# A change to a kernel

A Trainium2 kernel in raw Bass. Each change is traced through the code before it is run; then its result is given, and at the end why.

## The inputs

The reference program's inputs, by name, type and shape:

~~~text
x: float32 [1, 2048, 256]
ctx_1024: float32 [1, 1601, 256]
L0_attn_gamma: float32 [256]
L0_attn_beta: float32 [256]
L0_attn_W_in: float32 [256, 1024]
L0_attn_conv_w: float32 [512, 4]
L0_attn_conv_b: float32 [512]
L0_attn_W_x: float32 [512, 48]
L0_attn_W_dt: float32 [16, 512]
L0_attn_b_dt: float32 [512]
L0_attn_A_log: float32 [512, 16]
L0_attn_D_skip: float32 [512]
L0_attn_W_out: float32 [512, 256]
L0_xattn_W_out: float32 [256, 256]
L0_ffn_router_W: float32 [256, 8]
L0_ffn_router_b: float32 [8]
L0_ffn_ln_g: float32 [8, 256]
L0_ffn_ln_b: float32 [8, 256]
L0_ffn_W1: float32 [8, 256, 1024]
L0_ffn_b1: float32 [8, 1024]
L0_ffn_W2: float32 [8, 1024, 256]
L0_ffn_b2: float32 [8, 256]
L1_attn_wq: float32 [256, 256]
L1_attn_bq: float32 [256]
L1_attn_wk: float32 [256, 256]
L1_attn_bk: float32 [256]
L1_attn_wv: float32 [256, 256]
L1_attn_bv: float32 [256]
L1_attn_wo: float32 [256, 256]
L1_attn_bo: float32 [256]
L1_attn_rel_emb: float32 [80, 16]
L1_attn_grep_w: float32 [8, 16]
L1_attn_grep_b: float32 [8]
L1_attn_grep_a: float32 [1, 16, 1, 1]
L1_xattn_w_q: float32 [256, 256]
L1_xattn_w_k: float32 [256, 256]
L1_xattn_w_v: float32 [256, 256]
L1_xattn_w_o: float32 [256, 256]
L1_ffn_Wg: float32 [8, 256]
L1_ffn_W1: float32 [8, 512, 256]
L1_ffn_W2: float32 [8, 256, 512]
L1_ffn_W3: float32 [8, 512, 256]
~~~

## The kernel

This version passes the check below. Parts that the changes do not touch are left out, as marked.

~~~python
from contextlib import ExitStack, contextmanager
import concourse.bass as bass
# ... lines 3 to 8 stand in the diff
ALU = mybir.AluOpType
ACT = mybir.ActivationFunctionType
AX_X = mybir.AxisListType.X
P = 128
S = 2048
D = 256
DB = D // P
TILES = S // P
GT = 4
GS = GT * P
GROUPS = S // GS
EPS = 1e-5
@contextmanager
def semaphores(nc, name):
    taken = []
    def sem(n):
        taken.append(nc.alloc_semaphore(f"{name}_{n}"))
        return taken[-1]
    yield sem
    nc.clear_and_free_semaphores(taken)
    nc.all_engine_barrier()
def make_identity(nc, keep):
    zeroed = keep.enter_context(nc.semaphore("ident_zeroed"))
# ... lines 32 to 45 left out
def tile_stats(nc, constants, X, t):
    def tile(a):
        return a[:, bass.ds(t, 1), :].rearrange("p a b -> p (a b)")
    return nc.vector.bn_stats(tile(constants[3]), tile(X))
def normalise(nc, name, X, xT, constants, to=None, affine=None, affine_loaded=None, arrived=None, out=None):
    ident, _, eps, stats = constants
    to = X if to is None else to
    BY_ACT = 1
    BY_DVE = GT - BY_ACT
    with ExitStack() as ctx:
        def sb(n, shape, dt=F32):
            return ctx.enter_context(nc.sbuf_tensor(f"{name}_{n}", shape, dt))
        sem = ctx.enter_context(semaphores(nc, name))
        turned = [ctx.enter_context(nc.psum_tensor(f"{name}_turned{g}", [P, DB, GS], F32)) for g in range(GROUPS if xT is not None else 0)]
# ... lines 60 to 63 left out
        turned_ready, kept_by_act, kept_by_dve, stored = sem("turned_ready"), sem("kept_by_act"), sem("kept_by_dve"), sem("stored")
        def keep(activation, g, b):
            where = xT[:, b, g * GS:(g + 1) * GS]
            if activation:
                if affine is None:
                    return nc.scalar.activation(where, turned[g][:, b, :], ACT.Identity)
                return nc.scalar.activation(where, turned[g][:, b, :], ACT.Identity, bias=affine[1][:, b:b + 1], scale=affine[0][:, b:b + 1])
            if affine is None:
                return nc.vector.tensor_copy(where, turned[g][:, b, :])
            return nc.vector.tensor_scalar(where, turned[g][:, b, :], affine[0][:, b:b + 1], affine[1][:, b:b + 1], ALU.mult, ALU.add)
        with nc.Block() as block:
            @block.vector
            def _(dve):
# ... lines 77 to 83 left out
                nc.vector.tensor_tensor(diff[:], stats[:, :, 1], stats[:, :, 4], ALU.subtract).then_inc(small, 1)
# ... lines 85 to 99 left out
                for g in range(GROUPS + 2):
                    if g < GROUPS:
                        for t in range(g * GT + BY_ACT, (g + 1) * GT):
                            nc.vector.tensor_scalar(to[:, t, :], X[:, t, :], rstd[:, t:t + 1], shift[:, t:t + 1],
                                                    ALU.mult, ALU.add).then_inc(normed_by_dve, 1)
                    if g >= 2 and xT is not None:
                        dve.wait_ge(turned_ready, (g - 1) * DB)
                        keep(False, g - 2, DB - 1).then_inc(kept_by_dve, 1)
                dve.wait_ge(normed_by_dve, BY_DVE * GROUPS)
                if xT is not None:
                    dve.wait_ge(kept_by_dve, GROUPS)
            @block.scalar
            def _(act):
                act.wait_ge(small, 6)
                nc.scalar.activation(root[:], var[:], ACT.Sqrt, bias=eps[:]).then_inc(root_ready, 1)
# ... lines 115 to 117 left out
                for g in range(GROUPS + 1):
                    if g < GROUPS:
                        for t in range(g * GT, g * GT + BY_ACT):
                            nc.scalar.activation(to[:, t, :], X[:, t, :], ACT.Identity, bias=shift[:, t:t + 1],
                                                 scale=rstd[:, t:t + 1]).then_inc(normed_by_act, 1)
                    if g >= 1 and xT is not None:
                        for b in range(DB - 1):
                            act.wait_ge(turned_ready, (g - 1) * DB + b + 1)
                            keep(True, g - 1, b).then_inc(kept_by_act, 1)
                act.wait_ge(normed_by_act, BY_ACT * GROUPS)
                if xT is not None:
                    act.wait_ge(kept_by_act, (DB - 1) * GROUPS)
            if out is not None:
                @block.sync
                def _(sp):
                    for g in range(GROUPS):
                        sp.wait_ge(normed_by_act, (g + 1) * BY_ACT)
                        sp.wait_ge(normed_by_dve, (g + 1) * BY_DVE)
                        sp.dma_start(out[:, g * GT:(g + 1) * GT, :], to[:, g * GT:(g + 1) * GT, :]).then_inc(stored, 16)
                    sp.wait_ge(stored, GROUPS * 16)
            if xT is None:
                return
            @block.tensor
            def _(pe):
                for g in range(GROUPS):
                    pe.wait_ge(normed_by_act, (g + 1) * BY_ACT)
                    pe.wait_ge(normed_by_dve, (g + 1) * BY_DVE)
                    for b in range(DB):
                        for t in range(GT):
                            last = nc.tensor.transpose(turned[g][:, b, t * P:(t + 1) * P], to[:, g * GT + t, b * P:(b + 1) * P], ident[:])
                        last.then_inc(turned_ready, 1)
def state_space(nc, X, xT, constants, w, x_arrived):
    ident = constants[0]
    DI = w["W_out"].shape[1] * P
# ... lines 152 to 158 left out
    with ExitStack() as outer:
# ... lines 160 to 184 left out
        with ExitStack() as ctx:
            def sb(n, shape, dt_=F32):
                return ctx.enter_context(nc.sbuf_tensor(f"mamba_{n}", shape, dt_))
            loads, w_arrived = loads_ahead(nc, ctx, "mamba_first", {"w_in": w["W_in"][:, :, 0:DI], "w_x": w["W_x"], "w_dt": w["W_dt"]})
            w_in, w_x, w_dt = loads["w_in"], loads["w_x"], loads["w_dt"]
            normed = x[:].rearrange("p m s -> p (m s)")[:, 0:TILES * D].rearrange("p (t d) -> p t d", d=D)
            normalise(nc, "mamba_norm", X, xT, constants, to=normed, affine=(gamma, beta),
# ... lines 192 to 199 left out
            with nc.Block() as block:
# ... lines 201 to 206 left out
                def _(pe):
                    pe.wait_ge(*w_arrived)
                    for m in range(IB):
# ... lines 210 to 212 left out
                        for g in range(GROUPS):
                            for b in range(DB):
                                last = nc.tensor.matmul(ps[:, half + g, :], w_in[:, b, m * P:(m + 1) * P], xT[:, b, g * GS:(g + 1) * GS],
# ... lines 216 to 236 left out
                def _(act):
                    act.wait_ge(params, PARAMS * 16)
                    for m in range(IB + 1):
                        if m < IB:
                            act.wait_ge(inner_ps, m + 1)
                            nc.scalar.activation(inner[:, m, TAPS - 1:], ps[:, 4 * (m % 2):4 * (m % 2) + 4, :].rearrange("p a b -> p (a b)"),
                                                 ACT.Identity).then_inc(inner_kept, 1)
                        if m:
                            act.wait_ge(convolved, m)
                            nc.scalar.activation(x[:, m - 1, :], dt[:, m - 1, :], ACT.Silu, bias=conv_b[:, m - 1:m]).then_inc(x_ready, 1)
                    act.wait_ge(small_ps, 1)
                    for g in range(GROUPS):
                        nc.scalar.activation(small[:, g * GS:(g + 1) * GS], ps[0:RANK + 2 * NS, g, :], ACT.Identity).then_inc(small_kept, 1)
                    for m in range(IB):
                        half = 4 * ((m + 1) % 2)
                        act.wait_ge(positive, m + 1)
                        nc.scalar.activation(dt[:, m, :], ps[:, half:half + 4, :].rearrange("p a b -> p (a b)"), ACT.Abs,
                                             bias=b_dt[:, m:m + 1]).then_inc(magnitude, 1)
                        act.wait_ge(magnitude, m + 1)
                        nc.scalar.activation(dt[:, m, :], dt[:, m, :], ACT.Exp, scale=-1.0).then_inc(a_ready, 1)
                    nc.scalar.activation(rate[:], a_log[:], ACT.Exp).then_inc(rate_ready, 1)
                    for m in range(IB):
                        act.wait_ge(a_ready, m + 1)
                        nc.scalar.activation(dt[:, m, :], dt[:, m, :], ACT.Ln, bias=1.0).then_inc(logged, 1)
# ... lines 261 to 288 left out
        with ExitStack() as ctx:
            def sb(n, shape, dt_=F32):
                return ctx.enter_context(nc.sbuf_tensor(f"mamba_{n}", shape, dt_))
# ... lines 292 to 312 left out
            with nc.Block() as block:
                @block.sync
                def _(sp):
                    def load(c, state_no, h):
                        cols = slice(c * C, (c + 1) * C)
                        sp.dma_start(b_all[h][:], spread_dram[bass.ds(state_no, 1), cols].broadcast_to([P, C])).then_inc(b_loaded[h], 16)
                        sp.dma_start(c_all[h][:], spread_dram[bass.ds(state_no + NS, 1), cols].broadcast_to([P, C])).then_inc(c_loaded[h], 16)
# ... lines 320 to 347 left out
                def _(act):
                    for c in range(CHUNKS):
                        def body(state_no, h, i):
                            for m in range(IB):
                                act.wait_ge(state_ready, state_no * IB + (c * PER + m + 1 + NB - ND))
                                nc.scalar.activation(decay[m % ND][:], dt[:, m, c * C:(c + 1) * C], ACT.Exp,
                                                     scale=rate[:, m, bass.ds(state_no, 1)]).then_inc(decay_ready, 1)
                        states(act, c, body)
                        for m in range(IB):
                            act.wait_ge(summed, (c + 1) * PER - IB + m + 1 + NB)
                            nc.scalar.activation(y[:, m, c * C:(c + 1) * C], y_ps[:, m, :], ACT.Identity).then_inc(y_kept, 1)
                    act.wait_ge(y_kept, CHUNKS * IB)
                @block.vector
                def _(dve):
# ... lines 362 to 364 left out
                    for c in range(CHUNKS):
                        def body(state_no, h, i):
# ... lines 367 to 369 left out
                            def scan(m):
# ... lines 371 to 375 left out
                                nc.vector.tensor_tensor_scan(state[m][:], decay[m % ND][:], drive[m % ND][:],
                                                             carry[:, bass.ds(state_no, 1), m], ALU.mult, ALU.add).then_inc(state_ready, 1)
# ... lines 378 to 390 left out
                def _(pool):
                    pool.sem_inc(read_ready, NB)
                    pool.sem_inc(carried, NB)
                    for c in range(CHUNKS):
                        def body(state_no, h, i):
                            pool.wait_ge(c_loaded[h], i * 16 + (c * (NS // 2) * 16 + 16))
                            for m in range(IB):
                                pool.wait_ge(state_ready, state_no * IB + (c * PER + m + 1 + NB))
                                if c == 0:
                                    nc.gpsimd.tensor_copy(carry[:, bass.ds(state_no, 1), m], state[m][:, C - 1:C]).then_inc(carried, 1)
# ... lines 401 to 403 left out
        with ExitStack() as ctx:
            def sb(n, shape, dt_=F32):
                return ctx.enter_context(nc.sbuf_tensor(f"mamba_{n}", shape, dt_))
# ... lines 407 to 413 left out
            with nc.Block() as block:
                @block.tensor
                def _(pe):
                    pe.wait_ge(wide_loaded, 32)
                    pe.sem_inc(gate_ready, 2)
                    with pe.Fori(0, GROUPS // 2) as i:
                        for h in range(2):
                            g = i * 2 + h
                            for m in range(IB):
                                pe.wait_ge(gate_kept, g * IB + (m + 1))
                                for b in range(DB):
                                    last = nc.tensor.matmul(gate_ps[m % 2][:], w_gate[:, b, m * P:(m + 1) * P], xT[:, b, bass.ds(g * GS, GS)],
# ... lines 426 to 445 left out
                def _(dve):
                    dve.sem_inc(gated_ready, 2)
                    with dve.Fori(0, GROUPS // 2) as i:
                        for h in range(2):
                            g = i * 2 + h
                            for m in range(IB):
                                dve.wait_ge(gate_kept, g * IB + (m + 1 + 2))
                                nc.vector.tensor_tensor(gated[h][:, m, :], y[:, m, bass.ds(g * GS, GS)], gate[m % 2][:], ALU.mult).then_inc(gated_ready, 1)
                        for h in range(2):
                            g = i * 2 + h
                            dve.wait_ge(out_ready, g + 1)
                            x_g = X[:, bass.ds(g * GT, GT), :].rearrange("p a b -> p (a b)")
                            nc.vector.scalar_tensor_tensor(out=x_g, in0=x_g, scalar=2.0, in1=out_ps[h][:].rearrange("p a b -> p (a b)"),
                                                           op0=ALU.mult, op1=ALU.add).then_inc(X_ready, 1)
                            dve.wait_ge(X_ready, g + 1)
                            for t in range(GT):
                                tile_stats(nc, constants, X, g * GT + t).then_inc(stats_left, 1)
                    dve.wait_ge(stats_left, TILES)
def attend_context(nc, X, xT, ident, w, w_arrived, ahead):
    constants, ident = ident, ident[0]
    SCALE = float(D // 16) ** -0.5
    keysT, wo = w["contextT"], w["w_outT"]
    K = keysT.shape[-1]
    KT = -(-K // P)
# ... lines 470 to 486 stand in the diff
        share = [sb(f"share{h}", [P, 1]) for h in range(2)]
        scores = ctx.enter_context(nc.psum_tensor("ctx_scores", [P, 4 * 512], F32))
        turned = [ctx.enter_context(nc.psum_tensor(f"ctx_turned{h}", [P, CT, P], F32)) for h in range(2)]
# ... lines 490 to 498 stand in the diff
                    step(i * 2 + h, h, True)
            step(TILES - 2, 0, True)
            step(TILES - 1, 1, False)
        with nc.Block() as block:
            @block.sync
            def _(sp):
                for to, what, arrived in ahead:
# ... lines 506 to 546 stand in the diff
                    pe.wait_ge(probs_ready, k + 1)
                    turn(k, h, 0)
                    turn(k, h, 1)
                    if more:
                        score(k + 1, 1 - h, 0)
                    turn(k, h, 2)
                    turn(k, h, 3)
                    if more:
                        score(k + 1, 1 - h, 1)
                    for c in range(NC):
                        mix(k, h, c)
                pe.wait_ge(*w_arrived)
                for v in range(0, KT, VT):
                    if v:
                        pe.wait_ge(values_kept, 1)
                    for kt in range(v, min(v + VT, KT)):
                        for b in range(DB):
                            last = nc.tensor.matmul(scores[0:sizes[kt], (kt - v) * D:(kt - v + 1) * D],
                                                    keysT[:, b, kt * P:kt * P + sizes[kt]], wo[:, b, :],
# ... lines 566 to 588 stand in the diff
                    nc.vector.reciprocal(share[h][:], total[h][:]).then_inc(share_ready, 1)
                    dve.wait_ge(share_ready, k + 1)
                    dve.wait_ge(mixed_ready, k + 1)
                    x = X[:, bass.ds(k, 1), :].rearrange("p a b -> p (a b)")
                    nc.vector.scalar_tensor_tensor(out=x, in0=mixed[h][:, 0:D], scalar=share[h][:], in1=x,
# ... lines 594 to 622 stand in the diff
                steps(act, step)
def route_tiles(w):
    return 2 * S // P + w["router_b"].shape[0] - 1
def route_ahead(nc, keep, w):
    E, FF, NT = w["router_b"].shape[0], w["W1"].shape[-1], route_tiles(w)
    W1 = keep.enter_context(nc.sbuf_tensor("route_W1", [P, E * DB, FF], F32))
    zero = keep.enter_context(nc.sbuf_tensor("route_zero", [P, D], F32))
    slots = nc.dram_tensor("route_slots", [NT * P, D], F32).ap()
    rw = keep.enter_context(nc.sbuf_tensor("route_rw", [P, DB, E], F32))
    rb = keep.enter_context(nc.sbuf_tensor("route_rb", [E, 1], F32))
    W1_loaded = keep.enter_context(nc.semaphore("route_W1_loaded"))
    router_loaded = keep.enter_context(nc.semaphore("route_router_loaded"))
    slots_zeroed = keep.enter_context(nc.semaphore("route_slots_zeroed"))
    zero_ready = keep.enter_context(nc.semaphore("route_zero_ready"))
    with nc.Block() as block:
        @block.gpsimd
        def _(pool):
            nc.gpsimd.memset(zero[:], 0.0).then_inc(zero_ready, 1)
            pool.wait_ge(zero_ready, 1)
    ahead = [(rw[:], w["router_W"], router_loaded), (rb[:], w["router_b"], router_loaded),
             (W1[:].rearrange("p (e b) f -> p e b f", e=E), w["W1"], W1_loaded),
             (slots.rearrange("(p j) d -> p j d", p=P), zero[:].unsqueeze(1).broadcast_to([P, NT, D]), slots_zeroed)]
    return (W1, rw, rb, slots, W1_loaded, router_loaded, slots_zeroed), ahead
HEADS = 16
W = D // HEADS
PARTS = 3
def heads_ahead(nc, context):
    K = context.shape[-1]
    k_dram = nc.dram_tensor("heads_k", [PARTS, D, K], BF16).ap()
    v_dram = nc.dram_tensor("heads_v", [P, -(-K // P), D], F32).ap()
    return k_dram, v_dram
def route_to_two(nc, X, xT, ident, w, kept, heads, context, w_kT, w_vT):
    constants = ident
    ident, _, eps, stats = constants
# ... lines 657 to 662 left out
    hat = xT[:].rearrange("p b s -> p (b s)").rearrange("p (t d) -> p t d", d=D)
    answers = nc.dram_tensor("route_answers", [NT * P, D], F32).ap()
    bias_dram = nc.dram_tensor("route_bias", [E, 3, FF + D], BF16).ap()
    with ExitStack() as outer:
# ... lines 667 to 675 left out
        with ExitStack() as ctx:
            def sb(n, shape, dt=F32):
                return ctx.enter_context(nc.sbuf_tensor(f"route_{n}", shape, dt))
# ... lines 679 to 687 left out
            before = sb("before", [P, P], BF16)
# ... lines 689 to 700 left out
            turned = ctx.enter_context(nc.psum_tensor("route_turned", [P, TILES, E], F32))
            prefix = ctx.enter_context(nc.psum_tensor("route_prefix", [P, TILES, E], F32))
            count = ctx.enter_context(nc.psum_tensor("route_count", [P, 512], F32))
            small_loaded, logits_ready, logitsT_kept, turned_ready = sem("small_loaded"), sem("logits_ready"), sem("logitsT_kept"), sem("turned_ready")
# ... lines 705 to 708 left out
            with nc.Block() as block:
# ... lines 710 to 720 left out
                def _(pe):
                    pe.wait_ge(router_loaded, 32)
                    for c in range(4):
                        for b in range(DB):
                            last = nc.tensor.matmul(logit_ps[:, c, :], rw[:, b, :], xT[:, b, c * 512:(c + 1) * 512],
# ... lines 726 to 728 left out
                    for t in range(TILES):
                        last = nc.tensor.transpose(turned[:, t, :], logitsT[:, t * P:(t + 1) * P], ident[0:E, 0:E])
                    last.then_inc(turned_ready, 1)
# ... lines 732 to 742 left out
                def _(pool):
# ... lines 744 to 755 left out
                    G.tensor_tensor(left[:], b12[:], parts[:, 0, :], ALU.subtract).then_inc(parts_ready, 1)
# ... lines 757 to 759 left out
                    G.tensor_tensor(b12[:], left[:], parts[:, 1, :], ALU.subtract).then_inc(parts_ready, 1)
# ... lines 761 to 763 left out
                def _(act):
                    act.wait_ge(var_ready, 1)
                    nc.scalar.activation(root[:], var[:], ACT.Sqrt, bias=eps[:]).then_inc(root_ready, 1)
                    act.wait_ge(logits_ready, 1)
                    act.wait_ge(router_loaded, 32)
                    nc.scalar.activation(logitsT[:].rearrange("p (a b) -> p a b", a=4), logit_ps[:], ACT.Identity,
                                         bias=rb[:]).then_inc(logitsT_kept, 1)
                    act.wait_ge(shift_ready, 1)
                    for t in range(TILES):
                        nc.scalar.activation(hat[:, t, :], X[:, t, :], ACT.Identity, bias=shift[:, t:t + 1], scale=rstd[:, t:t + 1]).then_inc(hat_ready, 1)
                    act.wait_ge(gap_ready, 1)
                    nc.scalar.activation(egap[:], gap[:], ACT.Exp).then_inc(egap_ready, 1)
                    act.wait_ge(hat_ready, TILES)
                @block.vector
                def _(dve):
# ... lines 779 to 788 left out
                    link(V.tensor_tensor(slot1[:], stats[:, :, 1], stats[:, :, 4], ALU.subtract))
# ... lines 790 to 796 left out
                    dve.wait_ge(turned_ready, 1)
                    link(V.tensor_copy(logits[:], turned[:]))
                    dve.wait_ge(iotas, 5)
                    def pick(which, values, top):
                        link(V.tensor_reduce(top[:], values[:], AX_X, ALU.max))
                        link(V.tensor_tensor(hit[:], values[:], top[:].unsqueeze(2).broadcast_to(TE), ALU.is_equal))
# ... lines 803 to 811 left out
                    V.tensor_tensor(gap[:], runner[:], best[:], ALU.subtract).then_inc(gap_ready, 1)
# ... lines 813 to 823 left out
                    link(V.tensor_tensor(base[:], upto[:], tiles_of[:], ALU.subtract))
                    link(V.tensor_scalar(base[:], base[:], float(P), None, ALU.mult))
                    link(V.tensor_tensor(slot[:], prefix[:], base[:].unsqueeze(1).broadcast_to(TE), ALU.add))
                    for n, which in enumerate((first, second)):
# ... lines 828 to 835 left out
        with ExitStack() as ctx:
            def sb(n, shape, dt=F32):
                return ctx.enter_context(nc.sbuf_tensor(f"route_{n}", shape, dt))
# ... lines 839 to 853 left out
            scattered, turned_ready, rowsT_ready = sem("scattered"), sem("turned_rows"), sem("rowsT_ready")
# ... lines 855 to 867 left out
            def expert_of(eng, k):
                return eng.value_load(expert[0:1, bass.ds(k, 1)], min_val=0, max_val=E - 1)
            with nc.Block() as block:
                @block.gpsimd
                def _(pool):
                    nc.gpsimd.memset(ones3[:], 1.0).then_inc(ones_ready, 1)
                    pool.wait_ge(slots_zeroed, 16)
                    for t in range(TILES):
                        for n in range(2):
                            nc.gpsimd.indirect_dma_start(slots, bass.IndirectOffsetOnAxis(ap=position[:, n, t:t + 1], axis=0),
                                                         hat[:, t, :], None).then_inc(scattered, 16)
                @block.sync
                def _(sp):
                    def load_rows(k, h):
                        sp.dma_start(rows[h][:], slots[bass.ds(k * P, P), :]).then_inc(rows_loaded[h], 16)
                    def load_b1(k, h):
                        e = expert_of(sp, k)
                        sp.dma_start(b1[h][:], bias_dram[bass.ds(e, 1), :, 0:FF].rearrange("a b c -> (a b) c")).then_inc(b1_loaded[h], 16)
                    def load_b2(k, h):
                        e = expert_of(sp, k)
                        sp.dma_start(b2[h][:], bias_dram[bass.ds(e, 1), :, FF:FF + D].rearrange("a b c -> (a b) c")).then_inc(b2_loaded[h], 16)
                    def step(k, j, h, follow):
                        if follow >= 2:
                            sp.wait_ge(turned_ready, k + 1)
# ... lines 892 to 895 left out
                        sp.dma_start(answers[bass.ds(k * P, P), :], answer[h][:]).then_inc(stored[h], 16)
# ... lines 897 to 907 left out
                def _(pe):
                    def turn(j, h):
# ... lines 910 to 912 left out
                        last.then_inc(turned_ready, 1)
                    def first_product(k, j, h, half):
# ... lines 915 to 918 left out
                        n = slice(half * 512, half * 512 + 512)
                        nc.tensor.matmul(hidden_ps[h][:, n], ones3[:], b1[h][:, n], start=True, stop=False)
                        for b in range(DB):
                            last = nc.tensor.matmul(hidden_ps[h][:, n], rowsT[h][:, b, :],
                                                    W1[:, bass.ds(e * DB + b, 1), n].rearrange("p a b -> p (a b)"), start=False, stop=(b == DB - 1))
                        if half == 1:
                            last.then_inc(product_ready, 1)
                    def second_product(k, j, h):
# ... lines 927 to 930 left out
                        for f in range(FB):
                            if f % (FB // 2) == 0:
                                pe.wait_ge(hiddenT_kept, k * 2 + (2 * f // FB + 1))
                            last = nc.tensor.matmul(answer_ps[:, 0:D], hiddenT[:, f, :],
                                                    W2[:, bass.ds(e * FB + f, 1), :].rearrange("p a b -> p (a b)"), start=False, stop=(f == FB - 1))
# ... lines 936 to 958 left out
                def _(act):
                    def scale_rows(k, h):
                        e = expert_of(act, k)
                        act.wait_ge(turned_ready, k + 1)
                        for b in range(DB):
                            nc.scalar.activation(rowsT[h][:, b, :], turned_ps[:, b * P:(b + 1) * P], ACT.Identity,
                                                 bias=ln_b[:, bass.ds(e, 1), b], scale=ln_g[:, bass.ds(e, 1), b]).then_inc(rowsT_ready, 1)
# ... lines 966 to 968 left out
                    def step(k, j, h, follow):
# ... lines 970 to 975 left out
                        nc.scalar.activation(answer[h][:], answer_ps[:, 0:D], ACT.Identity).then_inc(answer_kept, 1)
# ... lines 977 to 984 left out
                def _(dve):
                    def step(k, j, h, follow):
                        for half in range(2):
                            dve.wait_ge(hiddenT_ready, k * 2 + (half + 1))
                            f = slice(half * FB // 2, (half + 1) * FB // 2)
                            nc.vector.tensor_copy(hiddenT[:, f, :], hiddenT_ps[:, f, :]).then_inc(hiddenT_kept, 1)
                    steps(dve, step)
        with ExitStack() as ctx:
# ... lines 993 to 998 left out
            K = context.shape[-1]
            KT = -(-K // P)
            ksize = [min(P, K - P * k) for k in range(KT)]
            keysT = W2[:].rearrange("p a b -> p (a b)")[:, 0:DB * K].rearrange("p (b k) -> p b k", b=DB)
            values = ctx.enter_context(nc.sbuf_tensor("combine_values", [P, KT, D], F32))
# ... lines 1004 to 1012 left out
            units = [(o, c, min(512, K - c)) for o in range(DB) for c in range(0, K, 512)]
            N = len(units)
            with nc.Block() as block:
                @block.sync
                def _(sp):
                    for to, what in ((keysT, context), (wk[:], w_kT), (wv[:], w_vT)):
                        sp.dma_start(to, what).then_inc(loaded, 16)
                    for n, (o, c, size) in enumerate(units):
# ... lines 1021 to 1023 left out
                    sp.wait_ge(value_kept, KT)
                    sp.dma_start(v_dram[:, 0:KT - 1, :], values[:, 0:KT - 1, :]).then_inc(values_stored, 16)
                    sp.dma_start(v_dram[0:ksize[-1], KT - 1, :], values[0:ksize[-1], KT - 1, :]).then_inc(values_stored, 16)
# ... lines 1027 to 1030 left out
                def _(pool):
                    for t in range(TILES):
                        for n in range(2):
                            nc.gpsimd.indirect_dma_start(got[:, 2 * t + n, :], None, answers,
                                                         bass.IndirectOffsetOnAxis(ap=position[:, n, t:t + 1], axis=0)).then_inc(fetched[t // GT], 16)
                @block.tensor
                def _(pe):
                    pe.wait_ge(loaded, 48)
                    for n in range(max(N, KT)):
# ... lines 1040 to 1055 left out
                def _(act):
                    for n in range(max(N + 1, KT)):
                        if n < N:
# ... lines 1059 to 1062 left out
                            nc.scalar.activation(parts[n % B][:, 0, 0:size], product[n % B][:, 0:size], ACT.Identity).then_inc(part1, 1)
                        if n < KT:
                            act.wait_ge(value_ready, n + 1)
                            nc.scalar.activation(values[0:ksize[n], n, :], value_ps[n % 2][0:ksize[n], 0:D], ACT.Identity).then_inc(value_kept, 1)
                        if 1 <= n <= N:
                            size = units[n - 1][2]
                            act.wait_ge(rest1, n)
                            nc.scalar.activation(parts[(n - 1) % B][:, 1, 0:size], rest[(n - 1) % B][:, 0:size], ACT.Identity).then_inc(part2, 1)
                    act.wait_ge(value_kept, KT)
                @block.vector
                def _(dve):
                    def cut(n):
                        if n < N:
                            size = units[n][2]
                            dve.wait_ge(part1, n + 1)
                            nc.vector.tensor_tensor(rest[n % B][:, 0:size], product[n % B][:, 0:size], parts[n % B][:, 0, 0:size],
                                                    ALU.subtract).then_inc(rest1, 1)
                        if n:
                            size = units[n - 1][2]
                            dve.wait_ge(part2, n)
                            nc.vector.tensor_tensor(parts[(n - 1) % B][:, 2, 0:size], rest[(n - 1) % B][:, 0:size],
                                                    parts[(n - 1) % B][:, 1, 0:size], ALU.subtract).then_inc(part3, 1)
# ... lines 1085 to 1108 left out
def self_attention_of_one(nc, X, xT, ident, w, w_arrived):
    constants, ident = ident, ident[0]
    H = 2
    with ExitStack() as ctx:
        def sb(n, shape, dt=F32):
            return ctx.enter_context(nc.sbuf_tensor(f"one_{n}", shape, dt))
        sem = ctx.enter_context(semaphores(nc, "one"))
# ... lines 1116 to 1124 left out
        with nc.Block() as block:
            @block.tensor
            def _(pe):
                pe.wait_ge(*w_arrived)
# ... lines 1129 to 1155 left out
            def _(dve):
                dve.wait_ge(*w_arrived)
# ... lines 1158 to 1173 left out
            def _(act):
                act.wait_ge(both_ready, 1)
                nc.scalar.activation(both[:].rearrange("p i o -> p (i o)"), product[0][:, 0, :], ACT.Identity).then_inc(both_kept, 1)
                with act.Fori(0, GROUPS // H) as i:
                    for h in range(H):
                        act.wait_ge(rows_ready, i * H + (h + 1))
                        nc.scalar.activation(X[:, bass.ds((i * H + h) * GT, GT), :], rows[h][:], ACT.Identity).then_inc(rows_kept, 1)
                act.wait_ge(rows_kept, GROUPS)
def attend_heads(nc, X, xT, ident, heads, w_qT, w_oT, K):
    constants, ident = ident, ident[0]
    SCALE = float(W) ** -0.5
    KT = -(-K // P)
# ... lines 1186 to 1188 left out
    ALL = ROWS + PARTS
    QUAD = 4
# ... lines 1191 to 1196 left out
    with ExitStack() as outer:
# ... lines 1198 to 1207 left out
        keys = [[keep(f"k{h}_{j}", [ALL, K], BF16) for j in range(QUAD)] for h in range(2)]
        values = keep("values", [P, KT, D])
# ... lines 1210 to 1213 left out
        def load_queries(sp, quad, h):
            for j in range(QUAD):
                for r, (a, _) in enumerate(PAIRS):
                    sp.dma_start(queries[h][j][r * W:(r + 1) * W, :],
                                 q_dram[a, bass.ds((quad * QUAD + j) * W, W), :]).then_inc(stack_loaded[h], 16)
        def load_keys(sp, quad, h):
            for j in range(QUAD):
                for r, (_, b) in enumerate(PAIRS):
                    sp.dma_start(keys[h][j][r * W:(r + 1) * W, :],
                                 k_dram[b, bass.ds((quad * QUAD + j) * W, W), :]).then_inc(stack_loaded[h], 16)
        with ExitStack() as ctx:
            def sb(n, shape, dt=F32):
                return ctx.enter_context(nc.sbuf_tensor(f"heads_{n}", shape, dt))
# ... lines 1227 to 1238 left out
            with nc.Block() as block:
                @block.sync
                def _(sp):
# ... lines 1242 to 1252 left out
                    sp.dma_start(values[:, 0:KT - 1, :], v_dram[:, 0:KT - 1, :]).then_inc(values_loaded, 16)
                    sp.dma_start(values[0:ksize[-1], KT - 1, :], v_dram[0:ksize[-1], KT - 1, :]).then_inc(values_loaded, 16)
# ... lines 1255 to 1257 left out
                def _(pool):
# ... lines 1259 to 1269 left out
                    for h in range(2):
                        for j in range(QUAD):
                            nc.gpsimd.memset(keys[h][j][ROWS:ALL, :], 1.0).then_inc(ones_made, 1)
# ... lines 1273 to 1289 left out
                def _(act):
                    for n in range(N + 1):
                        if n < N:
# ... lines 1293 to 1295 left out
                            nc.scalar.activation(parts[n % B][:, 0, :], product[n % B][:], ACT.Identity).then_inc(part1, 1)
                        if n:
                            act.wait_ge(rest1, n)
                            nc.scalar.activation(parts[(n - 1) % B][:, 1, :], rest[(n - 1) % B][:], ACT.Identity).then_inc(part2, 1)
                @block.vector
                def _(dve):
                    for n in range(N + 1):
                        if n < N:
                            dve.wait_ge(part1, n + 1)
                            nc.vector.tensor_tensor(rest[n % B][:], product[n % B][:], parts[n % B][:, 0, :], ALU.subtract).then_inc(rest1, 1)
                        if n:
                            dve.wait_ge(part2, n)
                            nc.vector.tensor_tensor(parts[(n - 1) % B][:, 2, :], rest[(n - 1) % B][:], parts[(n - 1) % B][:, 1, :],
                                                    ALU.subtract).then_inc(part3, 1)
        with ExitStack() as ctx:
            def sb(n, shape, dt=F32):
                return ctx.enter_context(nc.sbuf_tensor(f"heads_{n}", shape, dt))
            sem = ctx.enter_context(semaphores(nc, "heads"))
            probs = [sb(f"probs{h}", [P, QUAD, 512]) for h in range(2)]
            mixed = sb("mixed", [P, 512])
# ... lines 1316 to 1322 left out
            scores = [ctx.enter_context(nc.psum_tensor(f"heads_scores{p}", [P, 2, 512], F32)) for p in range(2)]
# ... lines 1324 to 1328 left out
            quad_done, values_ready, values_free, scores_ready, probs_ready, probs_free = (
                sem(n) for n in ("quad_done", "values_ready", "values_free", "scores_ready", "probs_ready", "probs_free"))
# ... lines 1331 to 1370 left out
            with nc.Block() as block:
# ... lines 1372 to 1409 left out
                def _(pool):
                    def copy_values(quad, h):
                        for k0, k1, r in ((0, KT - 1, P), (KT - 1, KT, ksize[-1])):
                            nc.gpsimd.tensor_copy(quad_values[h][0:r, k0:k1, :, 0:W],
                                                  values[0:r, k0:k1, :].rearrange("p k (a w) -> p k a w", w=W)[:, :, bass.ds(quad * QUAD, QUAD), :]).then_inc(
# ... lines 1415 to 1421 left out
                    pool.wait_ge(values_ready, 2 * QUADS)
                @block.tensor
                def _(pe):
# ... lines 1425 to 1447 left out
                    with pe.Fori(0, QUADS // 2) as i:
                        for h in range(2):
                            quad = i * 2 + h
                            n = len(first)
                            for step in order:
                                if step[0] == "score":
# ... lines 1454 to 1460 left out
                                    pe.wait_ge(probs_ready, quad * (2 * U) + (2 * u + p + 1))
# ... lines 1462 to 1469 left out
                                elif step[0] == "mix":
# ... lines 1471 to 1475 left out
                                    if u == 0 and p == 0:
                                        pe.wait_ge(values_ready, quad * 2 + 2)
                                    pe.wait_ge(probs_ready, quad * (2 * U) + (2 * u + p + 1 + 2))
# ... lines 1479 to 1493 left out
                                elif step[0] != "keep":
                                    ahead, kind, g, at, c = step
# ... lines 1496 to 1503 left out
                def _(act):
                    act.sem_inc(probs_ready, 2)
                    act.wait_ge(ones_made, 1)
                    with act.Fori(0, QUADS) as quad:
                        for u, (g, k) in enumerate(units):
# ... lines 1509 to 1511 left out
                            for p in range(2):
                                act.wait_ge(scores_ready, quad * (2 * U) + (2 * u + p + 1))
                                nc.scalar.activation(probs[u % 2][0:m, 2 * p:2 * p + 2, c:512], scores[p][0:m, :, c:512], ACT.Exp,
                                                     scale=SCALE).then_inc(probs_ready, 1)
                @block.vector
                def _(dve):
                    V = nc.vector
                    def piece(n, g, at, c, groups_before):
# ... lines 1520 to 1527 left out
                        if at == (QUAD - 1, GT - 1) and c == g:
# ... lines 1529 to 1534 left out
                            V.tensor_tensor(most_rest[:], most[:], most_parts[:, 0, :], ALU.subtract).then_inc(chained, 1)
# ... lines 1536 to 1544 left out
                    with dve.Fori(0, QUADS // 2) as i:
                        for h in range(2):
                            quad = i * 2 + h
                            n = len(first)
                            cut = len([p for p in first if p[0] == "max" and p[2] == (QUAD - 1, GT - 1) and p[3] == p[1]])
                            for step in order:
# ... lines 1551 to 1566 left out
                                elif step[0] in (0, 1):
                                    ahead, kind, g, at, c = step
# ... lines 1569 to 1573 left out
        with ExitStack() as ctx:
            attendedT = [ctx.enter_context(nc.sbuf_tensor(f"heads_attendedT{h}", [P, DB, P], F32)) for h in range(2)]
            turned = [ctx.enter_context(nc.psum_tensor(f"heads_attended_ps{h}", [P, 512], F32)) for h in range(2)]
            out_ps = [ctx.enter_context(nc.psum_tensor(f"heads_out_ps{h}", [P, 512], F32)) for h in range(2)]
            turned_ready, turned_kept, out_ready, added, stats_left = (
# ... lines 1579 to 1613 left out
def experts_choose(nc, X, xT, ident, w, rows_back):
# ... lines 1615 to 1626 left out
    with ExitStack() as outer:
# ... lines 1628 to 1632 left out
        with ExitStack() as ctx:
            def sb(n, shape, dt=F32):
                return ctx.enter_context(nc.sbuf_tensor(f"choice_{n}", shape, dt))
# ... lines 1636 to 1638 left out
            scores = sb("scores", [P, S])
# ... lines 1640 to 1648 left out
            n_above, wanted, top, negtop, total, share = (sb(n, [P, 1]) for n in ("n_above", "wanted", "top", "negtop", "total", "share"))
# ... lines 1650 to 1662 left out
            turned = [ctx.enter_context(nc.psum_tensor(f"choice_turned{h}", [P, 4, P], F32)) for h in range(2)]
# ... lines 1664 to 1666 left out
            rank_ready, turned_ready, turned_kept, hot_ready, hot_used, shares_ready = (
# ... lines 1668 to 1806 left out
            def sb(n, shape, dt=F32):
                return ctx.enter_context(nc.sbuf_tensor(f"choice_{n}", shape, dt))
# ... lines 1809 to 1940 left out
def program(nc, a, out):
    def weights(layer, *names):
        return {n: a[f"{layer}_{n}"] for n in names}
    with ExitStack() as keep:
        X = keep.enter_context(nc.sbuf_tensor("X", [P, TILES, D], F32))
        xT = keep.enter_context(nc.sbuf_tensor("xT", [P, DB, S], F32))
# ... lines 1947 to 2031 left out
~~~

## The check

Each version is built for the chip and then run in the instruction-level simulator with its race detector on. The run must end, and the outputs must be finite and agree with the reference within bounds. A version can fail by a data race, a semaphore race, a deadlock, NaN or inf, wrong values, a read of memory that it has not written, or a refusal by the build. The simulator fills memory that was never written with NaN and refuses most reads of bytes that still belong to an earlier tile.

## Change 1, to the kernel above

~~~diff
--- before.py
+++ after.py
@@ -3,6 +3,7 @@
 import numpy as np
 from concourse import mybir
 F32 = mybir.dt.float32
+F32R = mybir.dt.float32r
 BF16 = mybir.dt.bfloat16
 I32 = mybir.dt.int32
 U32 = mybir.dt.uint32
@@ -470,17 +471,18 @@
     sizes = [min(P, K - P * k) for k in range(KT)]
     CT = 4
     chunks = [range(c, min(c + CT, KT)) for c in range(0, KT, CT)]
-    BY_ACT = [c for c in range(len(chunks)) if c % 2 == 0]
-    BY_DVE = [c for c in range(len(chunks)) if c % 2]
+    PRODUCTS = [(0, 0), (0, 1), (1, 0)]
     VT = 8
     with ExitStack() as ctx:
         def sb(n, shape, dt=F32):
             return ctx.enter_context(nc.sbuf_tensor(f"ctx_{n}", shape, dt))
         sem = ctx.enter_context(semaphores(nc, "ctx"))
-        values = sb("values", [P, KT, D])
-        query = [sb(f"query{h}", [P, DB, P]) for h in range(2)]
+        KE = K + K % 2
+        keys = [sb(f"keys_{part}", [P, DB, KE], F32R) for part in ("high", "low")]
+        values = [sb(f"values_{part}", [P, KT, D], F32R) for part in ("high", "low")]
+        query = [[sb(f"query{h}_{part}", [P, DB, P], F32R) for part in ("high", "low")] for h in range(2)]
         probs = [sb(f"probs{h}", [P, K]) for h in range(2)]
-        probsT = [sb(f"probsT{h}", [P, KT, P]) for h in range(2)]
+        probsT = [[sb(f"probsT{h}_{part}", [P, KT, P], F32R) for part in ("high", "low")] for h in range(2)]
         top = [sb(f"top{h}", [P, 1]) for h in range(2)]
         negtop = [sb(f"negtop{h}", [P, 1]) for h in range(2)]
         total = [sb(f"total{h}", [P, 1]) for h in range(2)]
@@ -490,9 +492,11 @@
         mixed = [ctx.enter_context(nc.psum_tensor(f"ctx_mixed{h}", [P, 512], F32)) for h in range(2)]
         values_ready, values_kept = sem("values_ready"), sem("values_kept")
         query_ready, scores_ready, top_ready, negtop_ready = sem("query_ready"), sem("scores_ready"), sem("top_ready"), sem("negtop_ready")
-        probs_ready, turned_ready, kept_by_act, kept_by_dve = sem("probs_ready"), sem("turned_ready"), sem("kept_by_act"), sem("kept_by_dve")
+        probs_ready, turned_ready, high_kept, low_kept = sem("probs_ready"), sem("turned_ready"), sem("high_kept"), sem("low_kept")
+        keys_high, keys_low, values_high, query_high = sem("keys_high"), sem("keys_low"), sem("values_high"), sem("query_high")
         mixed_ready, share_ready, added, stats_left = sem("mixed_ready"), sem("share_ready"), sem("added"), sem("stats_left")
         NC = len(chunks)
+        value_pieces = [(0, VT, P), (VT, KT - 1, P), (KT - 1, KT, sizes[-1])]
         def steps(eng, step):
             with eng.Fori(0, TILES // 2 - 1) as i:
                 for h in range(2):
@@ -506,41 +510,44 @@
                     sp.dma_start(to, what).then_inc(arrived, 16)
             @block.gpsimd
             def _(pool):
+                def cut(k, h):
+                    tile = xT[:, :, bass.ds(k * P, P)]
+                    nc.gpsimd.tensor_copy(query[h][0][:], tile).then_inc(query_high, 1)
+                    pool.wait_ge(query_high, k + 1)
+                    nc.gpsimd.tensor_tensor(query[h][1][:], tile, query[h][0][:], ALU.subtract).then_inc(query_ready, 1)
                 for h in range(2):
-                    nc.gpsimd.tensor_copy(query[h][:], xT[:, :, h * P:(h + 1) * P]).then_inc(query_ready, 1)
+                    cut(h, h)
                 with pool.Fori(0, TILES // 2 - 1) as i:
                     for h in range(2):
                         pool.wait_ge(scores_ready, i * 2 + (h + 1))
-                        nc.gpsimd.tensor_copy(query[h][:], xT[:, :, bass.ds((i * 2 + (h + 2)) * P, P)]).then_inc(query_ready, 1)
+                        cut(i * 2 + (h + 2), h)
             @block.tensor
             def _(pe):
                 def score(k, h, part):
                     if part == 0:
                         pe.wait_ge(query_ready, k + 1)
                     for c in range(0, K, 512)[2 * part:2 * part + 2]:
-                        n = min(512, K - c)
-                        for b in range(DB):
-                            last = nc.tensor.matmul(scores[:, c:c + n], query[h][:, b, :], keysT[:, b, c:c + n],
-                                                    start=(b == 0), stop=(b == DB - 1))
+                        n = min(512, KE - c)
+                        terms = [(b, of_q, of_k) for b in range(DB) for of_q, of_k in PRODUCTS]
+                        for term in terms:
+                            b, of_q, of_k = term
+                            last = nc.tensor.matmul(scores[:, c:c + n], query[h][of_q][:, b, :], keys[of_k][:, b, c:c + n],
+                                                    start=(term == terms[0]), stop=(term == terms[-1]))
                     if part == 1:
                         last.then_inc(scores_ready, 1)
                 def turn(k, h, c):
                     if c >= 2:
-                        if c % 2 == 0:
-                            pe.wait_ge(kept_by_act, k * len(BY_ACT) + c // 2)
-                        else:
-                            pe.wait_ge(kept_by_dve, k * len(BY_DVE) + c // 2)
+                        pe.wait_ge(low_kept, k * NC + (c - 1))
                     for t, kt in enumerate(chunks[c]):
                         last = nc.tensor.transpose(turned[c % 2][0:sizes[kt], t, :], probs[h][:, kt * P:kt * P + sizes[kt]], ident[:])
                     last.then_inc(turned_ready, 1)
                 def mix(k, h, c):
-                    if c % 2 == 0:
-                        pe.wait_ge(kept_by_act, k * len(BY_ACT) + (c // 2 + 1))
-                    else:
-                        pe.wait_ge(kept_by_dve, k * len(BY_DVE) + (c // 2 + 1))
+                    pe.wait_ge(low_kept, k * NC + (c + 1))
                     for kt in chunks[c]:
-                        last = nc.tensor.matmul(mixed[h][:, 0:D], probsT[h][0:sizes[kt], kt, :], values[0:sizes[kt], kt, :],
-                                                start=(kt == 0), stop=(kt == KT - 1))
+                        for of_p, of_v in PRODUCTS:
+                            last = nc.tensor.matmul(mixed[h][:, 0:D], probsT[h][of_p][0:sizes[kt], kt, :], values[of_v][0:sizes[kt], kt, :],
+                                                    start=(kt == 0 and (of_p, of_v) == PRODUCTS[0]),
+                                                    stop=(kt == KT - 1 and (of_p, of_v) == PRODUCTS[-1]))
                     if c == NC - 1:
                         last.then_inc(mixed_ready, 1)
                 def step(k, h, more):
@@ -566,23 +573,26 @@
                                                     start=(b == 0), stop=(b == DB - 1))
                     last.then_inc(values_ready, 1)
                 pe.wait_ge(values_kept, 3)
+                pe.wait_ge(keys_low, 1 + 2 * (KE - K))
                 score(0, 0, 0)
                 score(0, 0, 1)
                 steps(pe, step)
             @block.vector
             def _(dve):
+                dve.wait_ge(*w_arrived)
                 def maximum(k, h):
                     dve.wait_ge(scores_ready, k + 1)
                     nc.vector.reduce_max(top[h][:], scores[:, 0:K], AX_X).then_inc(top_ready, 1)
                     dve.wait_ge(top_ready, k + 1)
                     nc.vector.tensor_scalar(negtop[h][:], top[h][:], -SCALE, None, ALU.mult).then_inc(negtop_ready, 1)
                 def step(k, h, more):
-                    for c in BY_DVE:
-                        dve.wait_ge(turned_ready, k * NC + (c + 1))
+                    for c in range(NC):
+                        dve.wait_ge(high_kept, k * NC + (c + 1))
                         n = len(chunks[c])
                         r = sizes[chunks[c][-1]] if n == 1 else P
-                        nc.vector.tensor_copy(probsT[h][0:r, chunks[c][0]:chunks[c][0] + n, :],
-                                              turned[c % 2][0:r, 0:n, :]).then_inc(kept_by_dve, 1)
+                        at = slice(chunks[c][0], chunks[c][0] + n)
+                        nc.vector.tensor_tensor(probsT[h][1][0:r, at, :], turned[c % 2][0:r, 0:n, :], probsT[h][0][0:r, at, :],
+                                                ALU.subtract).then_inc(low_kept, 1)
                     if more:
                         maximum(k + 1, 1 - h)
                     dve.wait_ge(probs_ready, k + 1)
@@ -594,29 +604,38 @@
                                                    op0=ALU.mult, op1=ALU.add).then_inc(added, 1)
                     dve.wait_ge(added, k + 1)
                     tile_stats(nc, constants, X, k).then_inc(stats_left, 1)
-                dve.wait_ge(values_ready, 1)
-                nc.vector.tensor_copy(values[:, 0:VT, :].rearrange("p a b -> p (a b)"), scores[:]).then_inc(values_kept, 1)
+                if KE > K:
+                    for part in keys:
+                        nc.vector.memset(part[:, :, K:KE], 0.0).then_inc(keys_low, 1)
+                dve.wait_ge(keys_high, 1)
+                nc.vector.tensor_tensor(keys[1][:, :, 0:K], keysT[:], keys[0][:, :, 0:K], ALU.subtract).then_inc(keys_low, 1)
+                for n, (t0, t1, r) in enumerate(value_pieces):
+                    dve.wait_ge(values_high, n + 1)
+                    nc.vector.tensor_tensor(values[1][0:r, t0:t1, :].rearrange("p a b -> p (a b)"),
+                                            scores[0:r, t0 % VT * D:(t0 % VT + t1 - t0) * D],
+                                            values[0][0:r, t0:t1, :].rearrange("p a b -> p (a b)"), ALU.subtract).then_inc(values_kept, 1)
                 maximum(0, 0)
                 steps(dve, step)
                 dve.wait_ge(stats_left, TILES)
             @block.scalar
             def _(act):
-                act.wait_ge(values_ready, 2)
-                nc.scalar.activation(values[:, VT:KT - 1, :].rearrange("p a b -> p (a b)"), scores[:, 0:(KT - 1 - VT) * D],
-                                     ACT.Identity).then_inc(values_kept, 1)
-                nc.scalar.activation(values[0:sizes[-1], KT - 1, :], scores[0:sizes[-1], (KT - 1 - VT) * D:(KT - VT) * D],
-                                     ACT.Identity).then_inc(values_kept, 1)
+                act.wait_ge(*w_arrived)
+                nc.scalar.activation(keys[0][:, :, 0:K], keysT[:], ACT.Identity).then_inc(keys_high, 1)
+                for n, (t0, t1, r) in enumerate(value_pieces):
+                    act.wait_ge(values_ready, min(n, 1) + 1)
+                    nc.scalar.activation(values[0][0:r, t0:t1, :].rearrange("p a b -> p (a b)"),
+                                         scores[0:r, t0 % VT * D:(t0 % VT + t1 - t0) * D], ACT.Identity).then_inc(values_high, 1)
                 def softmax(k, h):
                     act.wait_ge(negtop_ready, k + 1)
                     nc.scalar.activation(probs[h][:], scores[:, 0:K], ACT.Exp, bias=negtop[h][:], scale=SCALE,
                                          accum_out=total[h][:]).then_inc(probs_ready, 1)
                 def step(k, h, more):
-                    for c in BY_ACT:
+                    for c in range(NC):
                         act.wait_ge(turned_ready, k * NC + (c + 1))
                         n = len(chunks[c])
                         r = sizes[chunks[c][-1]] if n == 1 else P
-                        nc.scalar.activation(probsT[h][0:r, chunks[c][0]:chunks[c][0] + n, :], turned[c % 2][0:r, 0:n, :],
-                                             ACT.Identity).then_inc(kept_by_act, 1)
+                        nc.scalar.activation(probsT[h][0][0:r, chunks[c][0]:chunks[c][0] + n, :], turned[c % 2][0:r, 0:n, :],
+                                             ACT.Identity).then_inc(high_kept, 1)
                     if more:
                         softmax(k + 1, 1 - h)
                 softmax(0, 0)
~~~

### Trace

1. The diff, hunk by hunk.
   - Header: adds the name `F32R`.
   - `attend_context` allocations: `keys` (new high/low pair `[P, DB, KE]`), and `values`, `query`, `probsT` doubled to high/low in F32R. `probs` stays F32.
   - Semaphores: `kept_by_act`/`kept_by_dve` go; `high_kept`, `low_kept`, `keys_high`, `keys_low`, `values_high`, `query_high` come.
   - Pool: `cut` writes both query parts.
   - PE: three products per term in `score` and `mix`; `turn` and `mix` wait on `low_kept`; one wait on `keys_low`.
   - DVE: low parts of keys, values and probsT, plus a pad memset.
   - ACT: high parts.

2. Shapes. PE calls `turn(k, h, 0)` to `turn(k, h, 3)`, so NC is 4 and KT is 13 to 16. The copy uses `r = sizes[chunks[c][-1]] if n == 1 else P`, which fits KT = 13 (1537 ≤ K ≤ 1664). KT = 13 is used below. The value pieces are then (0,8), (8,12), (12,13).

3. Query. Does the low part read a finished high part? `tensor_copy(query[h][0]...).then_inc(query_high, 1)` precedes `pool.wait_ge(query_high, k + 1)`. For k = 0, 1 the count is 1, 2. The loop at i = 0 has k = 2, 3 and waits 3, 4; the last trip i = 6 has k = 14, 15 and waits 15, 16. Sixteen increments come in all. `query_ready` rises only after the low part, so PE's `query_ready >= k + 1` covers both parts. Rewriting `query[h]` for k+2 waits for `scores_ready >= k + 1`, which the last product of `score(k)` raises. Pool touches SBUF only. Sound.

4. Keys. ACT writes `keys[0][:, :, 0:K]` after `w_arrived`; DVE waits `keys_high >= 1`, subtracts and raises `keys_low`. With odd K two memsets also raise it, giving 3, and PE waits `1 + 2 * (KE - K)` = 3; with even K both are 1. The high memset covers column K only, bytes disjoint from ACT's. PE reads high parts through the chain ACT to DVE to PE. DVE reads `keysT` itself, and its new `dve.wait_ge(*w_arrived)` covers that. Every key byte PE reads, pad included, has a writer before that wait.

5. Values in `scores`, four PSUM banks. Round one fills tiles 0 to 7, and `values_ready` is 1. ACT waits `min(0, 1) + 1` = 1 and writes the high part; DVE waits `values_high >= 1`, reads the same banks and raises `values_kept` to 1. Can PE start round two while ACT still reads? PE waits `values_kept >= 1`, which follows DVE, which follows ACT. Round two writes columns 0 to 1279. ACT waits 2 for pieces 1 and 2.

6. Bank overlap of ACT and DVE there. After piece 1, ACT reads piece 2 at columns 1024 to 1279, bank 2. DVE meanwhile reads piece 1 at columns 0 to 1023, banks 0 and 1. The Trainium skill's PSUM page makes same bank and quadrant the collision condition; these banks differ. DVE's piece 2 waits `values_high >= 3`, after ACT has left bank 2. PE starts scores only at `values_kept >= 3`.

7. Turn and keep, k = 0. PE writes `turned[0]` (c=0) and `turned[1]` (c=1). ACT copies c=0 and raises `high_kept`; DVE then reads `turned[0]` while ACT reads `turned[1]`, separate one-bank tensors (4·128·4 = 2 KiB). `turn` c=2 waits `low_kept >= 1` and c=3 waits 2: exactly the chunk that shared the bank, and both readers are done by then. At k = 7 the waits are 29 and 30; at k = 15, 61 and 62, out of 64. For `turn(k+1, h, 0)`, PE has passed `mix(k, h, 3)`, which waits `k * 4 + 4`. The bank is free.

8. Does removing the two `kept_by` waits leave probsT high unguarded? `mix` waits `low_kept >= k * NC + (c + 1)`; that increment follows DVE's wait on `high_kept` for the same chunk. Overwriting `probsT[h]` at k+2 needs `turned_ready` of k+2, which PE issues after `mix(k)`; the Trainium skill states that PE matmuls complete in program order. Covered.

9. Cycles? PE: turn 0, 1, score part 0, turn 2, 3, score part 1, mixes. ACT and DVE do all four chunks before `softmax(k+1)` and `maximum(k+1)`. Chunks 2 and 3 wait for `low_kept` 1 and 2 of this step, which need turns 0 and 1, and stand behind the `query_ready` wait in score part 0, which needs only `scores_ready` of an earlier tile. `scores_ready` of k+1 comes after turn 3 without waiting for softmax k+1. No cycle appears. Score part 0 overwrites `scores` after `probs_ready >= k + 1`, so softmax k has read it.

10. Accumulation. Each score chunk has six terms, start on the first, stop on the last, in one bank. `mix` starts only at kt = 0, first product, and stops at kt = 12, third product; `mixed[h]` is its own tensor. The last chunk has `n = min(512, KE - 1536)`, even, and lies within 2048 columns. Readers take `0:K`, so the pad is unread.

11. Values. High is the F32R write of x, low is x minus that, and only low·low is dropped. Even if F32R stored full precision, low would be zero and the result right.

12. Operands and space. The low subtracts take one PSUM input and one SBUF input, starting at partition 0. The matmul operands of `score` and `mix` are all written as F32R. The DVE memset into an F32R tile for odd K is a build question on which the Trainium skill does not say. At K near 1600 the added space is roughly 13 + 25 + 13 + 2 KiB per partition, about 53. `route_W1` takes E·DB·FF·4 bytes, and the total is not formed here; this is a real remaining risk.

13. Weighing. No ordering, count or coverage fault was found. The riskiest new access is ACT and DVE both reading `turned[c % 2]` before PE rewrites it; `pe.wait_ge(low_kept, k * NC + (c - 1))` closes it. What remains is a refusal by the build, over space or the F32R memset. The forecast is a pass.

Verdict before the run: it passes the check (chance of passing: 69 in 100).

### Result

The version was refused by the build.

~~~text
AssertionError: memset: ap has dtype dt.float32r, which MEMSET cannot write (the compiler back end fails NEFF generation with NCC_IXCG864, an ISA check); memset a float32 bitcast of the access pattern instead, ap.bitcast(dt.float32), which fills it with the constant's float32 bits (a float32r matmul truncates the low 12 mantissa bits of whatever the tile holds)
  line 2046, in kernel: program(nc, args, out)
  line 1977, in program: attend_context(nc, X, xT, constants, *context, ahead)
  line 580, in attend_context: @block.vector
  line 609, in _: nc.vector.memset(part[:, :, K:KE], 0.0).then_inc(keys_low, 1)
~~~

## Trying a fix

Step 12 raised this fault as an open question. Line 609's `nc.vector.memset(part[:, :, K:KE], 0.0)` hands MEMSET a `dt.float32r` pattern, which fails NCC_IXCG864; its being reached means odd K. The pad must stay zeroed, through a float32 view. No other printed memset targets an F32R tile.

~~~diff
--- before.py
+++ after.py
@@ -607,5 +607,5 @@
                 if KE > K:
                     for part in keys:
-                        nc.vector.memset(part[:, :, K:KE], 0.0).then_inc(keys_low, 1)
+                        nc.vector.memset(part[:, :, K:KE].bitcast(F32), 0.0).then_inc(keys_low, 1)
                 dve.wait_ge(keys_high, 1)
                 nc.vector.tensor_tensor(keys[1][:, :, 0:K], keysT[:], keys[0][:, :, 0:K], ALU.subtract).then_inc(keys_low, 1)
~~~

The bitcast keeps the same bytes and the same increments, so `keys_low` still reaches 3, and zero bits survive the truncation of low mantissa bits. The refusal came before most of `attend_context` was built, so a second fault may follow: the SBUF total, another check on F32R operands, or accuracy if the F32R writes do not round the high parts. Those risks are real but smaller than the chance of a pass. Chance of passing: 77 in 100.

The patched version passed the check.

The pass confirms that the build accepts the bitcast. By the code the pad is still zeroed, the three `keys_low` increments stay, and the change gives up nothing; the patched version was not run on a chip. The patch cures the fault for the check. The forecast's "before most of `attend_context` was built" is false: the tiles and the sync, Pool and PE bodies stand before line 580, so only the rest of the DVE body and the ACT body remained.

## Why change 1 failed

The deciding rule comes from the build's own message: MEMSET cannot write a float32r access pattern, while a float32 view of the same bytes is allowed. Before the change nothing here could meet it. `values`, `query` and `probsT` took the default F32, the products read `keysT` directly over 0 to K, and there was no pad column to fill.

On a chip. The build refuses this version, so no program exists and nothing reaches a chip.

The trace in hindsight. Step 4 checked the counts and coverage of the pad memsets and not whether the opcode can write the dtype. Step 12 then named the F32R memset as a build question, and step 13 listed it as a remaining risk and still forecast a pass. The line and the dtype were both printed; the builder's rule was not. The input list prints `ctx_1024` with length 1601, an odd K, and `K + K % 2` and the guarded memset suggest that an odd K was expected. An F32R output of MEMSET deserved more weight than a residual doubt.

Step 11's "Even if F32R stored full precision, low would be zero and the result right" does not hold at full precision: by the message, a float32r matmul truncates the low 12 mantissa bits of what the tile holds, and a zero low part would not restore them. The pass shows only that the outputs are within bounds.

Step 12's sentence that the low subtracts take one PSUM input and one SBUF input is true only of values and probsT. The subtract for keys reads `keysT` and `keys[0]`, and the one for query reads `xT` and `query[h][0]`, two SBUF inputs each. The patched version passed with the steps' waits unchanged, so the run found no fault in that ordering.

To carry over. When a change gives a tile a new dtype such as float32r, check every instruction that writes the tile, memsets under a condition included, for whether that opcode can write the dtype. A doubt about such a write belongs in the verdict, not only in the list of remaining risks.
